# Token embedding, spectral mixing, low-frequency attention and grouped top-k mixture of experts

A Trainium2 kernel in raw Bass, and a series of changes to it. Each change is traced through the code, then its result is given.

The kernel runs as stages `a` to `e`, and each stage takes its own PSUM banks and semaphores, and in `b` to `e` its own SBUF tensors, through a `Stage` object and hands them back when it closes. `stage_d` walks 16 steps of four 128-token tiles: the tensor engine transposes, routes, runs the shared expert and counts, the scalar engine normalises and applies Sigmoid and Silu, the vector engine adds, ranks and selects experts, and the pool raises the variance to a power. Every semaphore in a stage's `stages` list is first raised by `CREDIT` = 2, so `finished(eng, sem, step)` holds an engine until increment number `step + 1`, and negative steps pass at once. Buffers such as `x`, `xT`, `h` and `scores` alternate by step parity, while `x_ps` is used in turn for transposes and for the down product. Inside the vector engine a `Chain` semaphore orders dependent instructions.

## The inputs

The reference program's inputs, by name, type and shape:

~~~text
x: int32 [32, 256]
L0_tok_codebook: float32 [2048, 256]
L0_tok_W1: float32 [256, 1024]
L0_tok_b1: float32 [1024]
L0_tok_W2: float32 [1024, 256]
L0_tok_b2: float32 [256]
L0_attn_q_w: float32 [1024, 256]
L0_attn_k_w: float32 [256, 256]
L0_attn_v_w: float32 [256, 256]
L0_attn_o_w: float32 [256, 1024]
L0_attn_dw_r: float32 [256, 1, 7]
L0_attn_pw_r: float32 [256, 256]
L0_attn_dw_i: float32 [256, 1, 7]
L0_attn_pw_i: float32 [256, 256]
L0_attn_gate_w: float32 [256, 256]
L0_attn_alpha_raw: float32 [1]
L0_ffn_gate_weight: float32 [64, 256]
L0_ffn_e_bias: float32 [64]
L0_ffn_w1: float32 [64, 128, 256]
L0_ffn_w2: float32 [64, 256, 128]
L0_ffn_w3: float32 [64, 128, 256]
L0_ffn_shared_gate: float32 [256, 256]
L0_ffn_shared_up: float32 [256, 256]
L0_ffn_shared_down: float32 [256, 256]
~~~

## The kernel

This version passes the check below. Parts that the changes do not touch are left out, as marked.

~~~python
from contextlib import ExitStack
import numpy as np
import concourse.bass as bass
from concourse import mybir
F32 = mybir.dt.float32
F16 = mybir.dt.float16
I32 = mybir.dt.int32
ALU = mybir.AluOpType
ACT = mybir.ActivationFunctionType
AX = mybir.AxisListType.X
P = 128
B, N, D = 32, 256, 256
T = B * N
TILES = T // P
DH = D // P
CODES, HID = 2048, 1024
HC = HID // P
CHUNK = 64
BINS = CHUNK // 2 + 1
LOW = 4
HIGH = BINS - LOW
TAPS = 7
PAD = TAPS - 1
LOWC = 2 * 2 * LOW
SPEC = LOWC + 2 * 2 * HIGH
NH, NKV, HD = 16, 4, 64
GROUPS = TILES // 8
E, TOPK, NG, TG, FF, CAP = 64, 8, 8, 4, 128, 256
HALVES = CAP // P
XW = D + E
SCALE = 2.5
NEG = -1.0e30
COUNT_MAX = 512.0
TRASH = T
CREDIT = 2
def finished(eng, sem, step):
    eng.wait_ge(sem, step + (1 + CREDIT))
def pool_finished(pool, k, sem, step):
    finished(pool, sem, step)
    pool.sem_inc(k.pool_waited, 1)
class Kept:
    pass
class Chain:
    def __init__(self, eng, sem):
        self.eng, self.sem, self.n = eng, sem, 0
    def mark(self, ins):
        ins.then_inc(self.sem, 1)
        self.n += 1
        return self.n
    def reach(self, n):
        self.eng.wait_ge(self.sem, n)
    def link(self, ins):
        self.reach(self.mark(ins))
    def restart(self):
        self.reach(self.n)
        self.eng.sem_clear(self.sem)
        self.n = 0
# ... lines 58 to 104 left out
def build(nc, d, out, sizes):
    ctx = ExitStack()
    with ctx:
        def sb(name, shape, dt=F32):
            return ctx.enter_context(nc.sbuf_tensor(name, shape, dt))
        def sem(name):
            return ctx.enter_context(nc.semaphore(name))
        k = Kept()
        k.dve_chain, k.act_chain, k.pool_chain = sem("dve_chain"), sem("act_chain"), sem("pool_chain")
        k.table = nc.dram_tensor("code_table", [CODES, 2 * D], F32)
        k.token_rows = nc.dram_tensor("token_rows", [T, XW], F32)
# ... lines 116 to 120 left out
        def part(n):
            at[0] += n
            return k.const[:, at[0] - n:at[0]]
# ... lines 124 to 146 left out
class Stage:
    def __init__(self, nc, tag):
        self.nc, self.tag, self.ctx = nc, tag, ExitStack()
    def __enter__(self):
        return self
    def __exit__(self, *a):
        return self.ctx.__exit__(*a)
    def sb(self, name, shape, dt=F32):
        return self.ctx.enter_context(self.nc.sbuf_tensor(f"{self.tag}_{name}", shape, dt))
    def bank(self, name, dt=F32):
        return self.ctx.enter_context(self.nc.psum_tensor(f"{self.tag}_ps_{name}", [P, 512], dt))
    def banks(self, name, n):
        return self.ctx.enter_context(self.nc.psum_tensor(f"{self.tag}_ps_{name}", [P, n, 512], F32))
    def sems(self, names):
        return [self.ctx.enter_context(self.nc.semaphore(f"{self.tag}_{n}")) for n in names.split()]
    def block(self):
        return self.ctx.enter_context(self.nc.Block())
def stage_a(nc, d, k):
    with Stage(nc, "a") as st:
# ... lines 166 to 173 left out
        def zpart(n):
            used[0] += n
            return k.z[:, used[0] - n:used[0]]
# ... lines 177 to 244 left out
        def _(pool):
            pool.wait_ge(c_loaded, 16 * 5)
            with pool.Fori(0, 8) as i:
                for par in range(2):
                    pool_finished(pool, k, var_ready, 2 * i + par)
                    nc.gpsimd.tensor_tensor(rstd[par], veps[par], k.cols[:, 4:5], ALU.pow).then_inc(rstd_ready, 1)
        @block.vector
        def _(dve):
            ch = Chain(dve, k.dve_chain)
            dve.wait_ge(w_loaded, 16 * 4)
            with dve.Fori(0, 4) as g:
                for r in range(4):
                    m, row = g * 4 + r, rows[r % 2]
                    finished(dve, down_done, m)
                    dve.wait_ge(row_stored[r % 2], g * 32 + 16 * (r // 2 + 1))
                    nc.vector.tensor_tensor(row[:, D:2 * D], down[r % 2][:, 0:D], b2, ALU.add).then_inc(row_read, 1)
                    finished(dve, row_read, m)
                    ch.link(nc.vector.bn_stats(stats, row[:, D:2 * D]))
                    ch.link(nc.vector.bn_aggr(mv[r % 2], stats))
                    nc.vector.tensor_scalar(veps[r % 2], mv[r % 2][:, 1:2], 1e-5, None, ALU.add).then_inc(var_ready, 1)
                    finished(dve, rstd_ready, m)
                    ch.link(nc.vector.tensor_scalar(row[:, 0:D], row[:, D:2 * D], mv[r % 2][:, 0:1], rstd[r % 2],
                                                    ALU.subtract, ALU.mult))
                    nc.vector.tensor_tensor(row[:, D:2 * D], row[:, 0:D], row[:, D:2 * D], ALU.add).then_inc(row_ready, 1)
                ch.restart()
def stage_b(nc, d, k):
    with Stage(nc, "b") as st:
# ... lines 272 to 294 left out
        BATCHES, PAIRS = B, B // 2
        @block.sync
        def _(sp):
            for s in stages:
                sp.sem_inc(s, CREDIT)
            sp.dma_start(pw[:, :, :, :], d["pw_T"].rearrange("r (c p) n -> p r c n", p=P)).then_inc(w_loaded, 16)
            sp.dma_start(gate_w[:, :, :], d["gate_wT"].rearrange("(c p) n -> p c n", p=P)).then_inc(w_loaded, 16)
            sp.dma_start(dw[:, :, :, :], d["dw"].rearrange("p (r c t) -> p r c t", r=2, c=DH)).then_inc(w_loaded, 16)
        @block.gpsimd
        def _(pool):
            def gather(s, slot):
                nc.gpsimd.tensor_copy(tile_idx[slot][:, :], k.idx[:, bass.ds(s * 2, 2)]).then_inc(idx_ready, 1)
                pool.wait_ge(idx_ready, s + 1)
                pool.sem_inc(k.pool_waited, 1)
                for t in range(2):
                    nc.gpsimd.indirect_dma_start(rows[slot][:, t, :], None, k.table[:, :],
                                                 bass.IndirectOffsetOnAxis(ap=tile_idx[slot][:, t:t + 1], axis=0),
                                                 bounds_check=CODES - 1).then_inc(rows_gathered[slot], 16)
            def keep(s, slot, rounds):
                pool.wait_ge(rows_gathered[slot], rounds)
                pool.sem_inc(k.pool_waited, 1)
                nc.gpsimd.tensor_copy(k.z[:, bass.ds(s * 2 * D, 2 * D)].rearrange("p (t n) -> p t n", t=2),
                                      rows[slot][:, :, D:2 * D]).then_inc(kept, 1)
                pool_finished(pool, k, kept, s)
                pool_finished(pool, k, dft_done, s)
            def z_add(s, slot):
                pool_finished(pool, k, summed, s)
                nc.gpsimd.tensor_tensor(k.z[:, bass.ds(s * 2 * D, 2 * D)], k.z[:, bass.ds(s * 2 * D, 2 * D)],
                                        total[slot % 2][:, :], ALU.add).then_inc(z_done, 1)
            def step(i, c, more=True):
                s = 4 * i + c
                slot = (c + 2) % 4
                if more or c + 2 < 8:
                    keep(s + 2, slot, i * 32 + 32 * ((c + 2) // 4 + 1))
                if more or c + 6 < 8:
                    gather(s + 6, slot)
                z_add(s, c % 4)
# ... lines 332 to 343 left out
        def _(pe):
# ... lines 345 to 383 left out
            def inverse(s, u):
                finished(pe, mixed_copied, s)
                finished(pe, summed, s - 2)
                for t in range(2):
                    for r in range(2):
                        mm = nc.tensor.matmul(back_ps[:, u, t * D:(t + 1) * D], k.idft_high[:, r, t, :], mix[u][:, r, :],
                                              start=r == 0, stop=r == 1)
                mm.then_inc(back_mm, 1)
            def body(i, j, last=PAIRS):
                pair, s = 2 * i + j, 4 * i + 2 * j
                if last > 2:
                    spectrum(i, 2 * j + 4)
                mixing(s, 0, pair, j % 2)
                if last > 1:
                    gate_up(s + 2)
                if last > 2:
                    spectrum(i, 2 * j + 5)
                mixing(s + 1, 1, pair, j % 2)
                if last > 1:
                    gate_turn(s + 2, 0)
                inverse(s, 0)
                if last > 1:
                    gate_up(s + 3)
                inverse(s + 1, 1)
                if last > 1:
                    gate_turn(s + 3, 1)
# ... lines 410 to 422 left out
        def _(act):
# ... lines 424 to 433 left out
            def tap0(s, pair, pair_par):
                finished(act, high_copied, s)
                finished(act, gelu_done, pair - 2)
                for c in range(DH):
                    for r in range(2):
                        last = nc.scalar.activation(conv[pair_par][:, c, r, :, :],
                                                    high[pair_par][:, c, r, :, :, 0:HIGH].rearrange("p u q l -> p (u q) l"),
                                                    ACT.Copy, scale=dw[:, r, c, 0:1])
                last.then_inc(first_tap, 1)
            def gate_fn(s, u):
                finished(act, gate_mm, s)
                finished(act, gate_turned, s - 2)
                nc.scalar.activation(spread[u][:, :, :], gate_ps[:, 0:DH * 4].unsqueeze(2).to_broadcast([P, DH * 4, CHUNK]),
                                     ACT.Tanh, scale=0.5 / CHUNK).then_inc(gate_ready, 1)
            def gate_copy(s, slot, first=False):
                finished(act, gate_turned, s)
                if not first:
                    finished(act, summed, s - 4)
                nc.scalar.activation(gate[slot][:, :], turn_ps[:, :], ACT.Copy).then_inc(gate_copied, 1)
            def gelu(pair, pair_par, first=False):
                finished(act, conv_done, pair)
                if not first:
                    finished(act, mixed, pair * 2 - 3)
                nc.scalar.activation(act_in[pair_par][:, :, :, :, :].rearrange("p c r u n -> p (c r u n)"),
                                     conv[pair_par][:, :, :, :, :].rearrange("p c r q l -> p (c r q l)"), ACT.Gelu
                                     ).then_inc(gelu_done, 1)
            def mix_copy(s, u):
                finished(act, mixed, s)
                finished(act, back_mm, s - 2)
                nc.scalar.activation(mix[u][:, :, :].rearrange("p r n -> p (r n)"), mix_ps[0:4 * HIGH, u, :],
                                     ACT.Copy).then_inc(mixed_copied, 1)
            def body(i, j, last=PAIRS):
                pair, s, nxt = 2 * i + j, 4 * i + 2 * j, (2 * j + 2) % 4
                if last > 2:
                    unpack(s + 4, 0, pair + 2, j % 2)
                mix_copy(s, 0)
                if last > 2:
                    unpack(s + 5, 1, pair + 2, j % 2)
                if last > 1:
                    gate_fn(s + 2, 0)
                mix_copy(s + 1, 1)
                if last > 2:
                    tap0(s + 5, pair + 2, j % 2)
                if last > 1:
                    gate_copy(s + 2, nxt)
                    gate_fn(s + 3, 1)
                    gate_copy(s + 3, nxt + 1)
                    gelu(pair + 1, (j + 1) % 2)
# ... lines 482 to 498 left out
        def _(dve):
            ch = Chain(dve, k.dve_chain)
            def convolve(pair, par):
                finished(dve, first_tap, pair)
                done = [0] * 4
                for tap in range(1, TAPS):
                    for g in range(4):
# ... lines 506 to 514 left out
                        else:
                            done[g] = ch.mark(ins)
            def sum_up(s, slot):
                finished(dve, back_mm, s)
                finished(dve, gate_copied, s)
                finished(dve, z_done, s - 2)
                nc.vector.scalar_tensor_tensor(out=total[slot % 2][:, :], in0=gate[slot][:, :], scalar=1.0,
                                               in1=back_ps[:, slot % 2, :], op0=ALU.add, op1=ALU.mult).then_inc(summed, 1)
            def body(i, j, last=PAIRS):
                pair, s = 2 * i + j, 4 * i + 2 * j
                if last > 1:
                    convolve(pair + 1, (j + 1) % 2)
                for u in range(2):
                    sum_up(s + u, (2 * j + u) % 4)
# ... lines 529 to 539 left out
            for j in range(2):
                body(rounds, j, last=2 - j)
            ch.restart()
def stage_c(nc, d, k):
    with Stage(nc, "c") as st:
# ... lines 545 to 567 left out
        INV = 1.0 / float(np.sqrt(HD))
        @block.sync
        def _(sp):
            for s in stages:
                sp.sem_inc(s, CREDIT)
            for w, name in ((q_w, "q_T"), (k_w, "k_T"), (v_w, "v_T"), (o_w, "o_T")):
                sp.dma_start(w[:, :, :], d[name].rearrange("(c p) n -> p c n", p=P)).then_inc(w_loaded, 16)
        @block.gpsimd
        def _(pool):
            with pool.Fori(0, GROUPS) as g:
                pool_finished(pool, k, kv_mm, g - 1)
                nc.gpsimd.tensor_copy(rows[:, :, :], k.low_T[:, :, bass.ds(g * P, P)]).then_inc(rows_ready, 1)
# ... lines 580 to 662 left out
        def _(dve):
            ch = Chain(dve, k.dve_chain)
            with dve.Fori(0, GROUPS) as g:
# ... lines 666 to 668 left out
                for n in range(4):
                    finished(dve, scores_mm, g * 4 + n)
                    finished(dve, turned, g * 4 + (n - 4) if n == 3 else g * 4 - 1)
                    ch.link(nc.vector.tensor_tensor(prob[:, n, :, :], psB[:, n, :].rearrange("p (i n) -> p i n", i=4),
                                                    k.mask.unsqueeze(1).to_broadcast([P, 4, P]), ALU.add))
                    ch.link(nc.vector.tensor_reduce(top[:, n, :], prob[:, n, :, :], AX, ALU.max))
                    nc.vector.tensor_scalar(shift[:, n, :], top[:, n, :], -INV, None, ALU.mult).then_inc(max_ready, 1)
                for n in range(4):
                    finished(dve, exp_done, g * 4 + n)
                    ch.link(nc.vector.reciprocal(rinv[:, n, :], rsum[:, n, :]))
                    nc.vector.tensor_tensor(prob[:, n, :, :], prob[:, n, :, :],
                                            rinv[:, n, :].unsqueeze(2).to_broadcast([P, 4, P]), ALU.mult
                                            ).then_inc(normed, 1)
                for n in range(2, 4):
# ... lines 683 to 694 left out
def stage_d(nc, d, k, out):
    QT = 4
    STEPS = TILES // QT
    QE = QT * E
    with Stage(nc, "d") as st:
# ... lines 700 to 720 left out
        biased = st.sb("biased", [P, QE])
        m1, n1 = st.sb("m1", [P, QT * NG * 4]), st.sb("n1", [P, QT * NG * 4])
        m2, n2, l2 = (st.sb(n, [P, QT * NG * 2]) for n in ("m2", "n2", "l2"))
        m3, n3, l3 = (st.sb(n, [P, QT * NG]) for n in ("m3", "n3", "l3"))
        ge, gt = st.sb("ge", [P, QT, NG * NG]), st.sb("gt", [P, QT, NG * NG])
        best = st.sb("best", [P, QT, 8])
        taken = st.sb("taken", [P, QE])
# ... lines 728 to 761 left out
        def _(pool):
# ... lines 763 to 765 left out
            with pool.Fori(0, STEPS) as s:
                pool_finished(pool, k, var_ready, s)
                pool_finished(pool, k, x_ready, s - 1)
                nc.gpsimd.tensor_tensor(rstd[:, :], veps[:, :], k.cols[:, 4:5].to_broadcast([P, QT]), ALU.pow
                                        ).then_inc(pow_done, 1)
                pool_finished(pool, k, pow_done, s)
# ... lines 772 to 774 left out
        def _(pe):
            def low_bins(i, c):
                s = 2 * i + c
                finished(pe, h_ready, s - 1)
                for t in range(QT):
                    mm = nc.tensor.matmul(low_ps[:, t // 2, t % 2 * D:(t % 2 + 1) * D], k.idft_low[:, QT * (c % 2) + t, :],
                                          k.att[:, bass.ds((i + c // 2) * D, D)], start=True, stop=True)
                mm.then_inc(low_mm, 1)
            def turn(s, par):
                finished(pe, x_ready, s)
                finished(pe, out_ready, s - 2)
                for t in range(QT):
                    for c in range(DH):
                        mm = nc.tensor.transpose(x_ps[:, c, t * P:(t + 1) * P], x[par][:, t, c * P:(c + 1) * P], k.ident)
                mm.then_inc(turned, 1)
            def routing(s, par):
                finished(pe, xT_ready, s)
                finished(pe, scores_ready, s - 1)
                for t in range(QT):
                    for c in range(DH):
                        mm = nc.tensor.matmul(route_ps[:, t * E:(t + 1) * E], xT[par][:, c, t * P:(t + 1) * P], route[:, c, :],
                                              start=c == 0, stop=c == DH - 1)
                mm.then_inc(route_mm, 1)
            def up(s, par, f):
                finished(pe, hidden_ready, s * 2 + (f - 1))
                for ps, o in ((gate_ps, 0), (up_ps, D)):
                    for c in range(DH):
                        mm = nc.tensor.matmul(ps[:, :], shared[:, c, o + f * P:o + (f + 1) * P], xT[par][:, c, :],
                                              start=c == 0, stop=c == DH - 1)
                mm.then_inc(up_mm, 1)
            def down_product(s):
                finished(pe, hidden_ready, s * 2 + 1)
                for t in range(QT):
                    for f in range(2):
                        mm = nc.tensor.matmul(x_ps[:, t // 2, t % 2 * D:(t % 2 + 1) * D], hidden[f][:, t * P:(t + 1) * P],
                                              down[:, f, :], start=f == 0, stop=f == 1)
                mm.then_inc(down_mm, 1)
            def count(s):
                finished(pe, chosen, s)
                finished(pe, total_ready, s - 1)
                finished(pe, counted, s - 1)
                for t in range(QT):
                    to = count_ps[:, t * E:(t + 1) * E]
                    nc.tensor.matmul(to, k.ones, before[:, :], start=True, stop=False)
                    for u in range(t):
                        nc.tensor.matmul(to, k.ones, sel[:, u * E:(u + 1) * E], start=False, stop=False)
                    mm = nc.tensor.matmul(to, k.tri, sel[:, t * E:(t + 1) * E], start=False, stop=True)
                mm.then_inc(counts_mm, 1)
            def body(i, par, last=STEPS):
                s, nxt = 2 * i + par, 1 - par
                up(s, par, 1)
                if last > 1:
                    turn(s + 1, nxt)
                    routing(s + 1, nxt)
                count(s)
                down_product(s)
                if last > 1:
                    up(s + 1, nxt, 0)
                if last > 2:
                    low_bins(i, par + 2)
            pe.wait_ge(w_loaded, 16 * 4)
            pe.wait_ge(counts_zeroed, 2)
            low_bins(0, 0)
            turn(0, 0)
            low_bins(0, 1)
            routing(0, 0)
            up(0, 0, 0)
            rounds = STEPS // 2 - 1
            with pe.Fori(0, rounds) as i:
                for par in range(2):
                    body(i, par)
            for par in range(2):
                body(rounds, par, last=2 - par)
        @block.scalar
        def _(act):
            def normalise(i, c):
                s, par = 2 * i + c, c % 2
                finished(act, rstd_ready, s)
                act.wait_ge(rows_stored[par], 16 * i + 16 * (c // 2 + 1))
                for t in range(QT):
                    ins = nc.scalar.activation(x[par][:, t, 0:D], h[par][:, t, :], ACT.Identity, scale=rstd[:, t:t + 1],
                                               bias=shift[:, t:t + 1])
                ins.then_inc(x_ready, 1)
            def turn_copy(s, par):
                finished(act, turned, s)
                finished(act, up_mm, 2 * s - 3)
                nc.scalar.activation(xT[par][:, :, :].rearrange("p c n -> p (c n)"),
                                     x_ps[:, :, :].rearrange("p c n -> p (c n)"), ACT.Copy).then_inc(xT_ready, 1)
            def score(s, par, first=False):
                finished(act, route_mm, s)
                finished(act, rows_ready, s - 2)
                nc.scalar.activation(scores[par][:, :], route_ps[:, 0:QE], ACT.Sigmoid).then_inc(scores_ready, 1)
            def silu_fn(s, f):
                finished(act, up_mm, s * 2 + f)
                finished(act, hidden_ready, s * 2 + (f - 2))
                nc.scalar.activation(silu[f][:, :], gate_ps[:, :], ACT.Silu).then_inc(silu_done, 1)
            def body(i, par, more=True):
                s, nxt = 2 * i + par, 1 - par
                silu_fn(s, 1)
                if more:
                    normalise(i, par + 1)
                    turn_copy(s + 1, nxt)
                    score(s + 1, nxt)
                    silu_fn(s + 1, 0)
            normalise(0, 0)
            finished(act, turned, 0)
            nc.scalar.activation(xT[0][:, :, :].rearrange("p c n -> p (c n)"),
                                 x_ps[:, :, :].rearrange("p c n -> p (c n)"), ACT.Copy).then_inc(xT_ready, 1)
            score(0, 0)
            silu_fn(0, 0)
            rounds = STEPS // 2 - 1
            with act.Fori(0, rounds) as i:
                for par in range(2):
                    body(i, par)
            for par in range(2):
                body(rounds, par, more=par == 0)
        @block.vector
        def _(dve):
            ch = Chain(dve, k.dve_chain)
            def tt(o, a, b, op):
                return nc.vector.tensor_tensor(o, a, b, op)
            def token_norm(s, par):
                finished(dve, low_mm, s)
                finished(dve, rstd_ready, s - 1)
                finished(dve, out_ready, s - 2)
                for b in range(2):
                    ch.mark(tt(h[par][:, 2 * b:2 * b + 2, :].rearrange("p t n -> p (t n)"), low_ps[:, b, :],
                               k.z[:, bass.ds(s * QT * D + b * 2 * D, 2 * D)], ALU.add))
                ch.reach(ch.n)
                for t in range(QT):
                    ch.mark(nc.vector.bn_stats(stats[:, t, :], h[par][:, t, :]))
                ch.reach(ch.n)
                for t in range(QT):
                    ch.mark(nc.vector.bn_aggr(mv[:, t, :], stats[:, t, :]))
                ch.reach(ch.n)
                nc.vector.tensor_scalar(neg_mean[:, :], mv[:, :, 0], -1.0, None, ALU.mult).then_inc(h_ready, 1)
                nc.vector.tensor_scalar(veps[:, :], mv[:, :, 1], 1e-5, None, ALU.add).then_inc(var_ready, 1)
            def choose(s, par):
                finished(dve, scores_ready, s)
                ch.link(tt(biased[:, :].rearrange("p (t e) -> p t e", t=QT), scores[par][:, :].rearrange("p (t e) -> p t e", t=QT),
                           bias[:, :].unsqueeze(1).to_broadcast([P, QT, E]), ALU.add))
                v = biased[:, :].rearrange("p (g a) -> p g a", a=2)
                ch.mark(tt(m1[:, :], v[:, :, 0], v[:, :, 1], ALU.max))
                ch.link(tt(n1[:, :], v[:, :, 0], v[:, :, 1], ALU.min))
                for (m, n), (mo, no, lo) in (((m1, n1), (m2, n2, l2)), ((m2, n2), (m3, n3, l3))):
                    mm, nn = (q[:, :].rearrange("p (g a) -> p g a", a=2) for q in (m, n))
                    ch.mark(tt(mo[:, :], mm[:, :, 0], mm[:, :, 1], ALU.max))
                    ch.mark(tt(lo[:, :], mm[:, :, 0], mm[:, :, 1], ALU.min))
                    ch.link(tt(no[:, :], nn[:, :, 0], nn[:, :, 1], ALU.max))
                    ch.link(tt(no[:, :], no[:, :], lo[:, :], ALU.max))
                ch.link(tt(m3[:, :], m3[:, :], n3[:, :], ALU.add))
                gs = m3[:, :].rearrange("p (t g) -> p t g", t=QT)
                for t in range(QT):
                    other = gs[:, t, :].unsqueeze(1).to_broadcast([P, NG, NG])
                    own = gs[:, t, :].unsqueeze(2).to_broadcast([P, NG, NG])
                    ch.mark(tt(ge[:, t, :].rearrange("p (g o) -> p g o", g=NG), other, own, ALU.is_ge))
                    ch.mark(tt(gt[:, t, :].rearrange("p (g o) -> p g o", g=NG), other, own, ALU.is_gt))
                ch.reach(ch.n)
                for q, a in ((ge, 0), (gt, 1)):
                    ch.mark(tt(q[:, :, :], q[:, :, :], k.tie[:, a, :, :].rearrange("p g o -> p (g o)").unsqueeze(1)
                               .to_broadcast([P, QT, NG * NG]), ALU.mult))
                ch.reach(ch.n)
                ch.link(tt(ge[:, :, :], ge[:, :, :], gt[:, :, :], ALU.add))
                ch.link(nc.vector.tensor_reduce(l3[:, :], ge[:, :, :].rearrange("p t (g o) -> p (t g) o", g=NG), AX, ALU.add))
                ch.link(nc.vector.tensor_scalar(l3[:, :], l3[:, :], float(TG), None, ALU.is_lt))
                ch.link(tt(biased[:, :].rearrange("p (g e) -> p g e", e=E // NG),
                           biased[:, :].rearrange("p (g e) -> p g e", e=E // NG),
                           l3[:, :].unsqueeze(2).to_broadcast([P, QT * NG, E // NG]), ALU.mult))
                for t in range(QT):
                    ch.mark(nc.vector.max(best[:, t, :], biased[:, t * E:(t + 1) * E]))
                ch.reach(ch.n)
                for t in range(QT):
                    ch.mark(nc.vector.match_replace(taken[:, t * E:(t + 1) * E], best[:, t, :],
                                                    biased[:, t * E:(t + 1) * E], NEG))
                ch.reach(ch.n)
                finished(dve, counts_mm, s - 1)
                tt(sel[:, :], taken[:, :], biased[:, :], ALU.not_equal).then_inc(chosen, 1)
                finished(dve, chosen, s)
            def weights(s, par):
                w = x[par][:, :, D:XW]
                ch.link(tt(w, scores[par][:, :].rearrange("p (t e) -> p t e", t=QT), sel[:, :].rearrange("p (t e) -> p t e", t=QT),
                           ALU.mult))
                ch.link(nc.vector.tensor_reduce(wsum[:, :], w, AX, ALU.add))
                ch.link(nc.vector.tensor_scalar(wsum[:, :], wsum[:, :], 1e-20, None, ALU.add))
                ch.link(nc.vector.reciprocal(winv[:, :], wsum[:, :]))
                nc.vector.scalar_tensor_tensor(out=w, in0=w, scalar=SCALE, in1=winv[:, :].unsqueeze(2).to_broadcast([P, QT, E]),
                                               op0=ALU.mult, op1=ALU.mult).then_inc(rows_ready, 1)
            def act_mul(s, f):
                finished(dve, silu_done, s * 2 + f)
                finished(dve, down_mm, s - 1)
                tt(hidden[f][:, :], up_ps[:, :], silu[f][:, :], ALU.mult).then_inc(hidden_ready, 1)
            def result(i, par):
                s = 2 * i + par
                finished(dve, down_mm, s)
                dve.wait_ge(out_stored[par], 16 * i + 16)
                for b in range(2):
                    ins = tt(res[par][:, 2 * b:2 * b + 2, :].rearrange("p t n -> p (t n)"), x_ps[:, b, :],
                             h[par][:, 2 * b:2 * b + 2, :].rearrange("p t n -> p (t n)"), ALU.add)
                ins.then_inc(out_ready, 1)
            def count(s):
                finished(dve, counts_mm, s)
                to = k.counts[:, 1:].rearrange("p (e t) -> p t e", e=E)[:, bass.ds(s * QT, QT), :]
                nc.vector.tensor_scalar(to, count_ps[:, 0:QE].rearrange("p (t e) -> p t e", t=QT), COUNT_MAX, None, ALU.min
                                        ).then_inc(counted, 1)
                ch.link(nc.vector.tensor_reduce(sel_sum[:, :], sel[:, :].rearrange("p (t e) -> p e t", t=QT), AX, ALU.add))
                tt(before[:, :], before[:, :], sel_sum[:, :], ALU.add).then_inc(total_ready, 1)
            ch.link(nc.vector.memset(k.zeros, 0.0))
            nc.vector.memset(before[:, :], 0.0).then_inc(counts_zeroed, 1)
            nc.vector.memset(k.counts[:, 0:1], 0.0).then_inc(counts_zeroed, 1)
            nc.vector.memset(l3[:, :], 0.0).then_inc(k.trash_zeroed, 1)
            ch.restart()
            dve.wait_ge(w_loaded, 16 * 4)
            def body(i, par, more=True):
                s = 2 * i + par
                if more:
                    token_norm(s + 1, 1 - par)
                act_mul(s, 0)
                choose(s, par)
                act_mul(s, 1)
                weights(s, par)
                result(i, par)
                count(s)
            token_norm(0, 0)
            ch.restart()
            rounds = STEPS // 2 - 1
            with dve.Fori(0, rounds) as i:
                for par in range(2):
                    body(i, par)
                ch.restart()
            for par in range(2):
                body(rounds, par, more=par == 0)
            ch.restart()
def stage_e(nc, d, k, out):
    PAIRS, LEAD, AHEAD, ROUND = E // 2, 4, 3, 4
    LOOPS = (PAIRS - LEAD) // 2
    with Stage(nc, "e") as st:
        w_loaded = st.sems("w_loaded0 w_loaded1 w_loaded2 w_loaded3")
        gathered = st.sems("gathered0 gathered1 gathered2 gathered3")
        added = st.sems("added0 added1")
        gi_ready, si_ready = st.sems("gi_ready si_ready")
        stages = st.sems("indices_ready counts_mm counts_copied bounds_ready tile_found picked compared turned xT_ready "
                         "gate_mm up_mm gate_ready hidden_ready down_mm weights_ready scaled")
        (indices_ready, counts_mm, counts_copied, bounds_ready, tile_found, picked, compared, turned, xT_ready,
         gate_mm, up_mm, gate_ready, hidden_ready, down_mm, weights_ready, scaled) = stages
        cts = st.sb("cts", [P, P], F16)
        bounds = st.sb("bounds", [P, 2])
# ... lines 1021 to 1038 left out
        def seen(s_sems, i, c):
            return s_sems[c % ROUND], 32 * i + 32 * (c // ROUND + 1)
# ... lines 1041 to 1044 left out
            def load(i, c):
                sp.dma_start(w[c][:, :], d["experts"][bass.ds(ROUND * i + c, 1), :, :].rearrange("a p n -> p (a n)")
                             ).then_inc(w_loaded[c], 16)
# ... lines 1048 to 1054 left out
        def _(pool):
            def gather(i, c):
# ... lines 1057 to 1065 left out
                for hf in range(HALVES):
                    nc.gpsimd.indirect_dma_start(x[slot][:, hf, :], None, k.token_rows[:, :],
                                                 bass.IndirectOffsetOnAxis(ap=gi[slot][:, hf:hf + 1], axis=0),
                                                 bounds_check=T - 1).then_inc(gathered[slot], 16)
            def add(i, c):
                s, par = ROUND * i + c, c % 2
                nc.gpsimd.tensor_copy(si[par][:, :], k.scatter_idx[:, bass.ds(s, 1), :].rearrange("p a h -> p (a h)")
# ... lines 1073 to 1079 left out
                for hf in range(HALVES):
                    nc.gpsimd.indirect_dma_start(out[:, :], bass.IndirectOffsetOnAxis(ap=si[par][:, hf:hf + 1], axis=0),
                                                 y[par][:, hf, :], None, bounds_check=T + CAP - 1, compute_op=ALU.add
                                                 ).then_inc(added[par], 16)
            for c in range(AHEAD):
                gather(0, c)
            for c in range(ROUND):
                gather(0, c + AHEAD)
                add(0, c)
            with pool.Fori(1, LOOPS) as i:
                for c in range(ROUND):
                    gather(i, c + AHEAD)
                    add(i, c)
            for c in range(2 * ROUND):
                if c + AHEAD < 2 * ROUND:
                    gather(LOOPS, c + AHEAD)
                add(LOOPS, c)
            for s in added:
                pool.wait_ge(s, 32 * (E // 2))
        @block.tensor
        def _(pe):
            def columns(q):
                finished(pe, counts_copied, q - 1)
                now = k.counts[:, bass.ds(q * P + 1, P)]
                last = k.counts[:, bass.ds(q * P, P)]
                nc.tensor.matmul(col_ps[:, 0:P], now, k.ident16, start=True, stop=True)
                nc.tensor.matmul(col_ps[:, P:P + 1], last, k.ident16[:, P - 1:P], start=True, stop=True
                                 ).then_inc(counts_mm, 1)
            def pick(q):
# ... lines 1109 to 1119 left out
            def turn(i, c):
                s, slot, par = ROUND * i + c, c % ROUND, c % 2
                pe.wait_ge(*seen(gathered, i, c))
                finished(pe, xT_ready, s - 2)
                for hf in range(HALVES):
                    for h in range(DH):
                        mm = nc.tensor.transpose(x_ps[par][:, h * CAP + hf * P:h * CAP + (hf + 1) * P],
                                                 x[slot][:, hf, h * P:(h + 1) * P], k.ident)
                mm.then_inc(turned, 1)
# ... lines 1129 to 1138 left out
            def contract(i, c):
# ... lines 1140 to 1145 left out
                mm.then_inc(down_mm, 1)
            def body(i, c, slots=True, more=True):
                if more:
                    turn(i, c + 1)
                if slots:
                    (columns if c % 2 == 0 else pick)(2 * i + (c // 2 + LEAD))
                contract(i, c)
                if more:
                    expand(i, c + 1)
            for q in range(LEAD):
# ... lines 1156 to 1162 left out
            for c in range(2 * ROUND):
                body(LOOPS, c, slots=False, more=c < 2 * ROUND - 1)
        @block.scalar
        def _(act):
# ... lines 1167 to 1174 left out
            def turn_copy(s, par):
                finished(act, turned, s)
                finished(act, up_mm, s - 2)
                nc.scalar.activation(xT[par][:, :, :].rearrange("p c n -> p (c n)"), x_ps[par][:, :], ACT.Copy
                                     ).then_inc(xT_ready, 1)
            def gate_fn(s, par):
                finished(act, gate_mm, s)
                finished(act, hidden_ready, s - 2)
                nc.scalar.activation(gate[par][:, :], gate_ps[:, 0:CAP], ACT.Silu).then_inc(gate_ready, 1)
            def scale(i, c):
# ... lines 1185 to 1192 left out
                ins.then_inc(scaled, 1)
            def body(i, c, slots=True, more=True):
                s = ROUND * i + c
                if more:
                    turn_copy(s + 1, (c + 1) % 2)
                if slots and c % 2 == 0:
                    column_copies(2 * i + (c // 2 + LEAD))
                scale(i, c)
                if more:
                    gate_fn(s + 1, (c + 1) % 2)
            for q in range(LEAD):
# ... lines 1204 to 1211 left out
            for c in range(2 * ROUND):
                body(LOOPS, c, slots=False, more=c < 2 * ROUND - 1)
        @block.vector
        def _(dve):
            ch = Chain(dve, k.dve_chain)
            def find_tile(q):
                finished(dve, bounds_ready, q)
                finished(dve, picked, q - 1)
                ch.link(nc.vector.tensor_scalar(hot[:, :], k.slot_row, bounds[:, 1:2], None, ALU.is_ge))
                nc.vector.scalar_tensor_tensor(out=hot[:, :], in0=k.slot_row, scalar=bounds[:, 0:1],
                                               in1=hot[:, :], op0=ALU.is_lt, op1=ALU.mult).then_inc(tile_found, 1)
            def find_token(q):
                finished(dve, picked, q)
                for hf in range(HALVES):
                    ch.mark(nc.vector.tensor_scalar(below[:, :, hf, :], pick_ps[:, :, hf * P:(hf + 1) * P],
                                                    k.cols[:, hf:hf + 1], None, ALU.is_le))
                ch.reach(ch.n)
                ch.link(nc.vector.tensor_reduce(fine[:, :], below[:, :, :, :].rearrange("p e h n -> p (e h) n"), AX, ALU.add))
                ch.mark(nc.vector.tensor_scalar(empty[:, :], fine[:, :], P - 0.5, None, ALU.is_ge))
                nc.vector.scalar_tensor_tensor(out=token[:, :].rearrange("p (e h) -> p e h", e=2),
                                               in0=pick_ps[:, :, CAP:CAP + HALVES], scalar=float(P),
                                               in1=fine[:, :].rearrange("p (e h) -> p e h", e=2),
                                               op0=ALU.mult, op1=ALU.add).then_inc(compared, 1)
                finished(dve, compared, q)
                ch.reach(ch.n)
                pair = token[:, :].rearrange("p (e h) -> p e h", e=2)
                ch.mark(nc.vector.tensor_copy(k.gather_idx[:, bass.ds(2 * q, 2), :], pair))
                ch.link(nc.vector.tensor_tensor(empty[:, :].rearrange("p (e h) -> p e h", e=2),
                                                empty[:, :].rearrange("p (e h) -> p e h", e=2),
                                                k.cols[:, 2:4].unsqueeze(1).to_broadcast([P, 2, HALVES]), ALU.mult))
                nc.vector.tensor_tensor(k.scatter_idx[:, bass.ds(2 * q, 2), :], pair,
                                        empty[:, :].rearrange("p (e h) -> p e h", e=2), ALU.add).then_inc(indices_ready, 1)
            def weight_columns(i, c):
                s, slot, par = ROUND * i + c, c % ROUND, c % 2
                dve.wait_ge(*seen(gathered, i, c))
                finished(dve, scaled, s - 2)
                nc.vector.tensor_copy(wcol[par][:, :], x[slot][:, :, bass.ds(s + D, 1)].rearrange("p h a -> p (h a)")
                                      ).then_inc(weights_ready, 1)
            def act_mul(i, c):
                s, par = ROUND * i + c, c % 2
                finished(dve, gate_ready, s)
                finished(dve, down_mm, s - 2)
                finished(dve, up_mm, s)
                nc.vector.tensor_tensor(hidden[par][:, :], up_ps[:, 0:CAP], gate[par][:, :], ALU.mult
                                        ).then_inc(hidden_ready, 1)
            def body(i, c, slots=True, more=True):
                if more:
                    weight_columns(i, c + 1)
                if slots:
                    (find_tile if c % 2 == 0 else find_token)(2 * i + (c // 2 + LEAD))
                if more:
                    act_mul(i, c + 1)
            for q in range(LEAD):
                find_tile(q)
                find_token(q)
            weight_columns(0, 0)
            act_mul(0, 0)
            ch.restart()
            with dve.Fori(0, LOOPS) as i:
# ... lines 1271 to 1273 left out
            for c in range(2 * ROUND):
                body(LOOPS, c, slots=False, more=c < 2 * ROUND - 1)
            ch.restart()
_IN = [("x", [P, TILES], I32), ("codes_T", [D, CODES], F32), ("tok_W1", [D, HID], F32), ("tok_b1", [P, HC], F32),
# ... lines 1278 to 1282 left out
def kernel(x, L0_tok_codebook, L0_tok_W1, L0_tok_b1, L0_tok_W2, L0_tok_b2, L0_attn_q_w, L0_attn_k_w, L0_attn_v_w,
# ... lines 1284 to 1289 left out
    def c(a):
        return _np.ascontiguousarray(a)
    def a_(a):
        return _np.asarray(a)
# ... lines 1294 to 1312 left out
    for name, shape, dt in _IN:
        assert list(arrays[name].shape) == shape, (name, arrays[name].shape)
        d[name] = nc.dram_tensor(f"in_{name}", shape, dt, kind="ExternalInput").ap()
    for name in ("c_f32", "c_high", "c_f16"):
        a = arrays[name]
        d[name] = nc.dram_tensor(f"in_{name}", a.shape, mybir.dt.from_np(a.dtype), kind="ExternalInput").ap()
    out = nc.dram_tensor("out_rows", [T + CAP, D], F32, kind="ExternalOutput")
# ... lines 1320 to 1323 left out
~~~

## The check

Each version is built for the chip and then run in the instruction-level simulator with its race detector on. The run must end, and the outputs must be finite and agree with the reference within bounds. A version can fail by a data race (a PSUM bank conflict among them), a semaphore race, a deadlock, NaN or inf, wrong values, a read of memory that it has not written, or a refusal by the build. The simulator fills memory that was never written with NaN and refuses most reads of bytes that still belong to an earlier tile.

## Change 1, to the kernel above

~~~diff
--- before.py
+++ after.py
@@ -823,15 +823,16 @@
             def body(i, par, last=STEPS):
                 s, nxt = 2 * i + par, 1 - par
                 up(s, par, 1)
+                if last > 2:
+                    low_bins(i, par + 2)
                 if last > 1:
                     turn(s + 1, nxt)
+                if last > 1:
                     routing(s + 1, nxt)
+                down_product(s)
                 count(s)
-                down_product(s)
                 if last > 1:
                     up(s + 1, nxt, 0)
-                if last > 2:
-                    low_bins(i, par + 2)
             pe.wait_ge(w_loaded, 16 * 4)
             pe.wait_ge(counts_zeroed, 2)
             low_bins(0, 0)
@@ -909,7 +910,7 @@
                 ch.reach(ch.n)
                 nc.vector.tensor_scalar(neg_mean[:, :], mv[:, :, 0], -1.0, None, ALU.mult).then_inc(h_ready, 1)
                 nc.vector.tensor_scalar(veps[:, :], mv[:, :, 1], 1e-5, None, ALU.add).then_inc(var_ready, 1)
-            def choose(s, par):
+            def rank_groups(s, par):
                 finished(dve, scores_ready, s)
                 ch.link(tt(biased[:, :].rearrange("p (t e) -> p t e", t=QT), scores[par][:, :].rearrange("p (t e) -> p t e", t=QT),
                            bias[:, :].unsqueeze(1).to_broadcast([P, QT, E]), ALU.add))
@@ -924,18 +925,19 @@
                     ch.link(tt(no[:, :], no[:, :], lo[:, :], ALU.max))
                 ch.link(tt(m3[:, :], m3[:, :], n3[:, :], ALU.add))
                 gs = m3[:, :].rearrange("p (t g) -> p t g", t=QT)
-                for t in range(QT):
-                    other = gs[:, t, :].unsqueeze(1).to_broadcast([P, NG, NG])
-                    own = gs[:, t, :].unsqueeze(2).to_broadcast([P, NG, NG])
-                    ch.mark(tt(ge[:, t, :].rearrange("p (g o) -> p g o", g=NG), other, own, ALU.is_ge))
-                    ch.mark(tt(gt[:, t, :].rearrange("p (g o) -> p g o", g=NG), other, own, ALU.is_gt))
+                other = gs.unsqueeze(2).to_broadcast([P, QT, NG, NG])
+                own = gs.unsqueeze(3).to_broadcast([P, QT, NG, NG])
+                ch.mark(tt(ge[:, :, :].rearrange("p t (g o) -> p t g o", g=NG), other, own, ALU.is_ge))
+                ch.mark(tt(gt[:, :, :].rearrange("p t (g o) -> p t g o", g=NG), other, own, ALU.is_gt))
                 ch.reach(ch.n)
                 for q, a in ((ge, 0), (gt, 1)):
                     ch.mark(tt(q[:, :, :], q[:, :, :], k.tie[:, a, :, :].rearrange("p g o -> p (g o)").unsqueeze(1)
                                .to_broadcast([P, QT, NG * NG]), ALU.mult))
                 ch.reach(ch.n)
                 ch.link(tt(ge[:, :, :], ge[:, :, :], gt[:, :, :], ALU.add))
-                ch.link(nc.vector.tensor_reduce(l3[:, :], ge[:, :, :].rearrange("p t (g o) -> p (t g) o", g=NG), AX, ALU.add))
+                ch.mark(nc.vector.tensor_reduce(l3[:, :], ge[:, :, :].rearrange("p t (g o) -> p (t g) o", g=NG), AX, ALU.add))
+            def choose(s, par):
+                ch.reach(ch.n)
                 ch.link(nc.vector.tensor_scalar(l3[:, :], l3[:, :], float(TG), None, ALU.is_lt))
                 ch.link(tt(biased[:, :].rearrange("p (g e) -> p g e", e=E // NG),
                            biased[:, :].rearrange("p (g e) -> p g e", e=E // NG),
@@ -986,11 +988,12 @@
             dve.wait_ge(w_loaded, 16 * 4)
             def body(i, par, more=True):
                 s = 2 * i + par
+                act_mul(s, 0)
                 if more:
                     token_norm(s + 1, 1 - par)
-                act_mul(s, 0)
+                rank_groups(s, par)
+                act_mul(s, 1)
                 choose(s, par)
-                act_mul(s, 1)
                 weights(s, par)
                 result(i, par)
                 count(s)
~~~

The change moves low_bins and down_product earlier on the tensor engine, splits choose into rank_groups and choose around act_mul(s, 1), puts act_mul(s, 0) before token_norm, and merges the per-t comparisons. Two things are to be checked: whether the waits of low_bins, token_norm, act_mul and down_product form no cycle, and whether the four-dimensional other and own give ge and gt the same pairs for every t.

`up(s, par, 1)` waits for `hidden_ready` index 2s, given by `act_mul(s, 0)`, now first in the vector body. That needs `silu_done` 2s and `down_mm` s - 1, both from earlier bodies or the start-up. `low_bins(i, par + 2)` waits for `h_ready` s + 1 from `token_norm(s + 1, 1 - par)`, which needs `low_mm` s + 1, `rstd_ready` s and `out_ready` s - 1, again earlier work. `down_product(s)` needs `act_mul(s, 1)`, whose `silu_fn(s, 1)` needs `up_mm` 2s + 1 and the earlier `hidden_ready` 2s - 1. No wait points forward. `routing(s + 1, nxt)` waits for `xT_ready` s + 1 ahead of `down_product(s)`, so `x_ps` has been copied; the Trainium skill's page "PSUM — Partial Sum Buffer" has matmuls start in program order.

`gs` is [128, 4, 8]. `gs.unsqueeze(2)` makes `other` at (t, g, o) equal `gs` at (t, o), and `gs.unsqueeze(3)` makes `own` equal `gs` at (t, g). The old slices gave the same pairs, and the output view still puts them at column 8g + o of row t. `choose` opens with `ch.reach(ch.n)`, which covers the marked reduction into `l3`.

Verdict: it passes the check.

Result: the version passed the check.

## Change 2, to the kernel above

~~~diff
--- before.py
+++ after.py
@@ -823,15 +823,16 @@
             def body(i, par, last=STEPS):
                 s, nxt = 2 * i + par, 1 - par
                 up(s, par, 1)
+                if last > 2:
+                    low_bins(i, par + 2)
                 if last > 1:
                     turn(s + 1, nxt)
+                if last > 1:
                     routing(s + 1, nxt)
+                down_product(s)
                 count(s)
-                down_product(s)
                 if last > 1:
                     up(s + 1, nxt, 0)
-                if last > 2:
-                    low_bins(i, par + 2)
             pe.wait_ge(w_loaded, 16 * 4)
             pe.wait_ge(counts_zeroed, 2)
             low_bins(0, 0)
@@ -870,9 +871,10 @@
                 nc.scalar.activation(silu[f][:, :], gate_ps[:, :], ACT.Silu).then_inc(silu_done, 1)
             def body(i, par, more=True):
                 s, nxt = 2 * i + par, 1 - par
+                if more:
+                    normalise(i, par + 1)
                 silu_fn(s, 1)
                 if more:
-                    normalise(i, par + 1)
                     turn_copy(s + 1, nxt)
                     score(s + 1, nxt)
                     silu_fn(s + 1, 0)
@@ -909,7 +911,7 @@
                 ch.reach(ch.n)
                 nc.vector.tensor_scalar(neg_mean[:, :], mv[:, :, 0], -1.0, None, ALU.mult).then_inc(h_ready, 1)
                 nc.vector.tensor_scalar(veps[:, :], mv[:, :, 1], 1e-5, None, ALU.add).then_inc(var_ready, 1)
-            def choose(s, par):
+            def rank_groups(s, par):
                 finished(dve, scores_ready, s)
                 ch.link(tt(biased[:, :].rearrange("p (t e) -> p t e", t=QT), scores[par][:, :].rearrange("p (t e) -> p t e", t=QT),
                            bias[:, :].unsqueeze(1).to_broadcast([P, QT, E]), ALU.add))
@@ -935,7 +937,9 @@
                                .to_broadcast([P, QT, NG * NG]), ALU.mult))
                 ch.reach(ch.n)
                 ch.link(tt(ge[:, :, :], ge[:, :, :], gt[:, :, :], ALU.add))
-                ch.link(nc.vector.tensor_reduce(l3[:, :], ge[:, :, :].rearrange("p t (g o) -> p (t g) o", g=NG), AX, ALU.add))
+                ch.mark(nc.vector.tensor_reduce(l3[:, :], ge[:, :, :].rearrange("p t (g o) -> p (t g) o", g=NG), AX, ALU.add))
+            def choose(s, par):
+                ch.reach(ch.n)
                 ch.link(nc.vector.tensor_scalar(l3[:, :], l3[:, :], float(TG), None, ALU.is_lt))
                 ch.link(tt(biased[:, :].rearrange("p (g e) -> p g e", e=E // NG),
                            biased[:, :].rearrange("p (g e) -> p g e", e=E // NG),
@@ -986,11 +990,12 @@
             dve.wait_ge(w_loaded, 16 * 4)
             def body(i, par, more=True):
                 s = 2 * i + par
+                act_mul(s, 0)
                 if more:
                     token_norm(s + 1, 1 - par)
-                act_mul(s, 0)
+                rank_groups(s, par)
+                act_mul(s, 1)
                 choose(s, par)
-                act_mul(s, 1)
                 weights(s, par)
                 result(i, par)
                 count(s)
~~~

The change moves low_bins and down_product earlier, runs normalise before silu_fn(s, 1), splits choose into rank_groups and choose around act_mul(s, 1), and puts act_mul(s, 0) before token_norm. Two things are to be checked: whether the reordered waits on rstd_ready, h_ready, silu_done and hidden_ready form no cycle, and whether choose waits for the l3 that rank_groups wrote for the same step.

`act_mul(s, 0)` needs `silu_done` 2s, which the previous scalar body or the start-up gave, and it releases `up(s, par, 1)` through `hidden_ready` 2s. `token_norm(s + 1, 1 - par)` follows and needs `low_mm` s + 1, `rstd_ready` s and `out_ready` s - 1, all from earlier bodies or the start-up. Its `h_ready` releases `low_bins(i, par + 2)`, and its `var_ready`, with `x_ready` s, releases the pool's power for the early `normalise`. `silu_fn(s, 1)` then needs `up_mm` 2s + 1, already on its way, and its `silu_done` releases `act_mul(s, 1)` and so `down_product(s)`. Every wait names work whose own waits lie further back, so no cycle forms. `routing(s + 1, nxt)` waits for `xT_ready` s + 1 before `down_product(s)` reuses `x_ps`.

In each body `rank_groups(s, par)` ends with `ch.mark` on the `tensor_reduce` into `l3`. `act_mul(s, 1)` increments `hidden_ready`, not the chain, so `ch.n` is unchanged when `choose(s, par)` starts. Its `ch.reach(ch.n)` waits for exactly that reduction before `l3` and `biased` are read.

Verdict: it passes the check.

Result: the version passed the check.

## Change 3, on top of change 1

~~~diff
--- before.py
+++ after.py
@@ -871,9 +871,10 @@
                 nc.scalar.activation(silu[f][:, :], gate_ps[:, :], ACT.Silu).then_inc(silu_done, 1)
             def body(i, par, more=True):
                 s, nxt = 2 * i + par, 1 - par
+                if more:
+                    normalise(i, par + 1)
                 silu_fn(s, 1)
                 if more:
-                    normalise(i, par + 1)
                     turn_copy(s + 1, nxt)
                     score(s + 1, nxt)
                     silu_fn(s + 1, 0)
~~~

The change moves normalise for step s + 1 ahead of silu_fn(s, 1) in the scalar engine's body and alters nothing else. Two things are to be checked: whether x[nxt] has been read by the turn and the row store of step s - 1 before normalise overwrites it, and whether rstd_ready for step s + 1 can arrive without silu_done from silu_fn(s, 1).

`normalise` writes `x[par][:, t, 0:D]` with `par = c % 2`, so step s + 1 reuses the buffer of step s - 1. `turn(s - 1, nxt)` read it and raised `turned`; the scalar queue itself waited for `turned` s - 1 before copying that step into `xT`, well before this body. The row store is guarded by `act.wait_ge(rows_stored[par], ...)` inside `normalise`, and that guard moves with it. Its threshold is 16i + 16 for c = 1 and 16i + 32 for c = 2, which is 16 above the previous step of that parity. The last write to those rows, `weights(s - 1)`, lies in the previous vector body.

`rstd_ready` s + 1 follows `var_ready` from `token_norm(s + 1, 1 - par)`. In the vector body only `act_mul(s, 0)` precedes that, with `silu_done` 2s from the previous scalar body or the start-up. The one waiter on `silu_done` 2s + 1 is `act_mul(s, 1)`, which stands after `token_norm` and `rank_groups`. The scalar engine therefore gets past `normalise` and reaches `silu_fn(s, 1)`, and no circle exists.

Verdict: it passes the check.

Result: the version passed the check.
